# A change to a kernel

A Trainium2 kernel in raw Bass. Each change is traced through the code before it is run; then its result is given, and at the end why.

## The inputs

From the reference program:

~~~python
kernel_name = 'mk_macaron_d1_jaxref_r8_e4ce5d'
~~~

The reference program's inputs, by name, type and shape:

~~~text
L0_attn_x: float32 [2, 512, 256]
L0_attn_ln1_g: float32 [256]
L0_attn_ln1_b: float32 [256]
L0_attn_ln2_g: float32 [256]
L0_attn_ln2_b: float32 [256]
L0_attn_tm_decay: float32 [256]
L0_attn_tm_first: float32 [256]
L0_attn_tm_mk: float32 [1, 1, 256]
L0_attn_tm_mv: float32 [1, 1, 256]
L0_attn_tm_mr: float32 [1, 1, 256]
L0_attn_Wk: float32 [256, 256]
L0_attn_Wv: float32 [256, 256]
L0_attn_Wr: float32 [256, 256]
L0_attn_Wo: float32 [256, 256]
L0_attn_cm_mk: float32 [1, 1, 256]
L0_attn_cm_mr: float32 [1, 1, 256]
L0_attn_Wkey: float32 [1024, 256]
L0_attn_Wval: float32 [256, 1024]
L0_attn_Wcr: float32 [256, 256]
L0_ffn_router_w: float32 [8, 256]
L0_ffn_shared_gate: float32 [176, 256]
L0_ffn_shared_up: float32 [176, 256]
L0_ffn_shared_down: float32 [256, 176]
L0_ffn_w_gate: float32 [8, 176, 256]
L0_ffn_w_up: float32 [8, 176, 256]
L0_ffn_w_down: float32 [8, 256, 176]
~~~

## The kernel

This version passes the check below. Parts that the changes do not touch are left out, as marked.

~~~python
from contextlib import ExitStack
import concourse.bass as bass
import numpy as np
from concourse import mybir
B, S, H = 2, 512, 256
E, I, TOPK = 8, 176, 2
FF = 4 * H
P = 128
T = S // P
KH = H // P
EC = E * I // P
SC = 3
TAIL = I - P
HALF = P // 2
ROUTER_AT = TAIL
QUAD = 32
QUAD_AT = ROUTER_AT // QUAD * QUAD
MC = FF // P
SLOTS = 4
ROWS = 6
LN_OF_PASS = [0, 1, 6, 7]
LN_OF_MIX = [2, 4]
LN_OF_CHAN = [3, 5]
BLOCK_OF_LN = [0, 1, 0, 0, 1, 1, 0, 1]
EPS = 1e-5
NO_HISTORY = -1e38
TINY = 1.1754944e-38
G1, B1, G2, B2, FIRST, MIX_R, MIX_K, MIX_V, CMIX_K, CMIX_R = range(10)
NVEC = 10
def expert_rows(c):
    first = c * P // I
    rows = min((first + 1) * I - c * P, P)
    return first, rows, (first + 1 if rows < P else None)
def ring_steps():
    def experts(j, lo, hi):
        return [("expert", j, c) for c in range(lo, hi)]
    def shared(j, s):
        return [("shared", j, s)]
    def mix(w, b):
        return [(w, b, 0)]
    def key(b, lo, hi):
        return [("key", b, i) for i in range(lo, hi)]
    return (experts(0, 0, 2) + shared(0, 0) + experts(0, 2, 5) + shared(0, 1) + experts(0, 5, 10) + shared(1, 0)
            + experts(0, 10, EC) + shared(1, 1)
            + experts(1, 0, 7)
            + mix("r", 0) + experts(1, 7, 8) + mix("k", 0) + mix("v", 0) + experts(1, 8, EC)
            + key(0, 0, 2) + mix("r", 1) + mix("k", 1) + mix("v", 1) + key(0, 2, 4)
            + key(1, 0, 4) + shared(2, 0)
            + shared(2, 1) + experts(2, 0, 10) + shared(3, 0) + experts(2, 10, EC) + shared(3, 1)
            + experts(3, 0, EC))
RING = ring_steps()
STEP = {step: n for n, step in enumerate(RING)}
ACT_READS = {"shared": 1, "expert": 1, "r": 2, "k": 0, "v": 0, "key": 2}
DVE_READS = {"shared": 1, "expert": 1, "r": 0, "k": 2, "v": 2, "key": 2}
def act_reads(n):
    return sum(ACT_READS[kind] + (kind == "shared" and i == 0) for kind, _, i in RING[:n + 1])
def dve_reads(n):
    return sum(DVE_READS[kind] for kind, _, _ in RING[:n + 1])
def macaron_kernel(nc, x_d, expert_gu_d, expert_down_d, shared_gu_d, shared_down_d,
                   rkv_d, wo_d, cr_d, key_d, val_d, vec_d, ident_d, tie_d, out_d):
    f32, f32r, bf16 = mybir.dt.float32, mybir.dt.float32r, mybir.dt.bfloat16
    ALU, ACT, AX = mybir.AluOpType, mybir.ActivationFunctionType, mybir.AxisListType
    ctx = ExitStack()
    with ctx:
        def sb(name, shape, dt=f32):
            return ctx.enter_context(nc.sbuf_tensor(name, shape, dt))
        def sem(name):
            return ctx.enter_context(nc.semaphore(name))
        expert_gu = sb("expert_gu", [P, EC, 2, KH, P], bf16)
        expert_down = sb("expert_down", [P, EC, H], bf16)
        shared_gu_hi = sb("shared_gu_hi", [P, SC, KH, P], f32r)
        shared_gu_lo = sb("shared_gu_lo", [P, SC, KH, P], f32r)
        shared_down_hi = sb("shared_down_hi", [P, 2, H], f32r)
        shared_down_lo = sb("shared_down_lo", [P, 2, H], f32r)
        r_w = sb("r_w", [P, KH, H])
        kv_hi = sb("kv_hi", [P, 2, KH, H], f32r)
        kv_lo = sb("kv_lo", [P, 2, KH, H], f32r)
        wo_w = sb("wo_w", [P, KH, H])
        cr_w = sb("cr_w", [P, KH, H])
        key_hi = sb("key_hi", [P, KH, FF], f32r)
        key_lo = sb("key_lo", [P, KH, FF], f32r)
        val_hi = sb("val_hi", [P, MC, H], f32r)
        val_lo = sb("val_lo", [P, MC, H], f32r)
        vec = sb("vec", [P, NVEC, KH])
        first_rel = sb("first_rel", [P, KH])
        ident = sb("ident", [P, P])
        ident_bf = sb("ident_bf", [P, P], bf16)
        tie = sb("tie", [P, E, E])
        minus_half = sb("minus_half", [P, T])
        X = sb("X", [P, B, T, H])
        X1 = sb("X1", [P, B, T, H])
        X2 = sb("X2", [P, B, T, H])
        normed = sb("normed", [P, B, T, H])
        stats = sb("stats", [P, 8, T, 6])
        mv = sb("mv", [P, 8, T, 2])
        var_eps = sb("var_eps", [P, 8, 2, T])
        rstd = sb("rstd", [P, 8, 2, T])
        offset = sb("offset", [P, B, T])
        actT_hi = sb("actT_hi", [P, B, KH, S], f32r)
        actT_lo = sb("actT_lo", [P, B, KH, S], f32r)
        actT_bf = sb("actT_bf", [P, B, KH, S], bf16)
        hT = sb("hT", [P, KH, S + 1])
        delta = sb("delta", [P, KH, S])
        mixed = sb("mixed", [P, 3, KH, S])
        row_max = sb("row_max", [P, B, T])
        shifted = sb("shifted", [P, B, T, E])
        sig_neg = sb("sig_neg", [P, B, T, E])
        weight = sb("weight", [P, B, T, E])
        row_sum = sb("row_sum", [P, B, T])
        row_inv = sb("row_inv", [P, B, T])
        pair = sb("pair", [P, T, E, E])
        beats = sb("beats", [P, T, E, E])
        rank = sb("rank", [P, T, E])
        comb = sb("comb", [P, T, E, 32], bf16)
        combT = sb("combT", [P, 2, S], bf16)
        comb_rows = sb("comb_rows", [P, ROWS, S], bf16)
        sig_bf = sb("sig_bf", [P, 2, S], bf16)
        inner = sb("inner", [P, EC, S], bf16)
        ww_rel = sb("ww_rel", [P, KH, S])
        e2 = sb("e2", [P, KH, S])
        e2_inv = sb("e2_inv", [P, KH, S])
        sig_r = sb("sig_r", [P, KH, S])
        silu_hi = sb("silu_hi", [P, SLOTS, S], f32r)
        silu_lo = sb("silu_lo", [P, SLOTS, S], f32r)
        key_stage = mixed[:, 0:2, :, :].rearrange("p a k s -> p (a k s)")
        val_stage = mixed[:, 1:3, :, :].rearrange("p a k s -> p (a k s)")
        shared_gu = sig_r[:].rearrange("p k s -> p (k s)")[:, 0:SC * KH * P]
        cr_in = e2_inv
        logitsT = delta[:, 0, :]
        sig_f = cr_in
        shared_down = e2[:, 0, 0:2 * H]
        shared_tail = [silu_hi[:, 2 * b, :] for b in range(B)]
        shared_main_hi = [silu_hi[:, 2 * b + 1, :] for b in range(B)]
        shared_main_lo = [silu_lo[:, 2 * b + 1, :] for b in range(B)]
        key_in = e2
        kv_stage = ww_rel[:].rearrange("p k s -> p (k s)")
        kv_in_hi = [[actT_hi[:, b], silu_hi[:, 0:KH]] for b in range(B)]
        kv_in_lo = [[actT_lo[:, b], silu_lo[:, 0:KH]] for b in range(B)]
        sig_cr = inner[:, 3:7, :].rearrange("p c s -> p (c s)").bitcast(f32).rearrange("p (t h) -> p t h", h=H)
        sig_key = inner[:, EC - 4:EC, :].rearrange("p c s -> p (c s)").bitcast(f32).rearrange("p (n s) -> p n s", s=S)
        rwkv = ww_rel
        bank = [ctx.enter_context(nc.psum_tensor(f"bank{n}", [P, S], f32)) for n in range(8)]
        OUT, TR = 4, 6
        def comb_all(j, c):
            return comb_rows[:, (j * EC + c) % ROWS, :]
        def ring_bank(n, side):
            return bank[2 * side + n % 2]
        def tok(n, t):
            return bank[n + t // 2][:, (t % 2) * H:(t % 2 + 1) * H]
        def pair_of(buf, q):
            return buf[:, 2 * q:2 * q + 2, :].rearrange("p t h -> p (t h)")
        x0_loaded = [sem(f"x0_loaded{h}") for h in range(2)]
        x1_loaded = sem("x1_loaded")
        ident_loaded = sem("ident_loaded")
        consts_loaded = sem("consts_loaded")
        shared_loaded = sem("shared_loaded")
        shared_down_loaded = sem("shared_down_loaded")
        GROUPS = [(0, 2), (2, 5), (5, 8), (8, 11)]
        gu_loaded = [sem(f"gu_loaded{n}") for n in range(len(GROUPS))]
        down_loaded = sem("down_loaded")
        kv_loaded = sem("kv_loaded")
        r_loaded = sem("r_loaded")
        wo_loaded = sem("wo_loaded")
        cr_loaded = sem("cr_loaded")
        key_loaded = sem("key_loaded")
        val_loaded = sem("val_loaded")
        stored = sem("stored")
        consts_ready = sem("consts_ready")
        shared_lo_ready = sem("shared_lo_ready")
        bn_done = sem("bn_done")
        aggr_done = sem("aggr_done")
        var_ready = sem("var_ready")
        normed_ready = sem("normed_ready")
# ... lines 174 to 179 left out
        dve_read_ring = sem("dve_read_ring")
# ... lines 181 to 203 left out
        kv_w_hi_ready = sem("kv_w_hi_ready")
# ... lines 205 to 222 left out
        val_lo_ready = sem("val_lo_ready")
        kv_w_lo_ready = sem("kv_w_lo_ready")
        x12_ready = sem("x12_ready")
        chan_done = sem("chan_done")
# ... lines 227 to 229 left out
        ring_filled = sem("ring_filled")
# ... lines 231 to 236 left out
        def x_half(b, h):
            return x_d[b].rearrange("(t p) h -> p t h", p=P)[:, 2 * h:2 * h + 2, :]
        @block.sync
        def _(sp):
# ... lines 241 to 245 left out
            sp.dma_start(X[:, 1, :, :], x_d[1].rearrange("(t p) h -> p t h", p=P)).then_inc(x1_loaded, 16)
            sp.dma_start(vec[:, :, :], vec_d).then_inc(consts_loaded, 16)
            sp.dma_start(tie[:, :, :], tie_d).then_inc(consts_loaded, 16)
            sp.wait_ge(gu_loaded[1], 16)
# ... lines 250 to 264 left out
        def _(pool):
            g = nc.gpsimd
            def inv_std(q, halves=range(2)):
                for h in halves:
                    tiles = slice(2 * h, 2 * h + 2)
                    pool.wait_ge(var_ready, 2 * q + h + 1)
                    g.tensor_tensor(rstd[:, q, 0, tiles], var_eps[:, q, 0, tiles], minus_half[:, tiles],
                                    ALU.pow).then_inc(rstd_ready, 1)
                if q in LN_OF_MIX:
                    g.tensor_tensor(rstd[:, q, 1, :], var_eps[:, q, 1, :], minus_half[:, :],
                                    ALU.pow).then_inc(inner_rstd_ready, 1)
            def half_residual(j):
                b = j % 2
                for h in range(2):
                    pool.wait_ge(normed_ready, T * LN_OF_PASS[j] + 2 * h + 2)
                    g.tensor_tensor(pair_of(X1[:, b], h), pair_of(normed[:, b], h),
                                    minus_half[:, 0:1].broadcast_to([P, 2 * H]), ALU.mult).then_inc(halved, 1)
                    pool.wait_ge(halved, 2 * (j - 1) + h + 1)
                    g.tensor_tensor(pair_of(X[:, b], h), pair_of(X[:, b], h), pair_of(X1[:, b], h),
                                    ALU.subtract).then_inc(half_residual_ready, 1)
            firsts = [0]
            def broadcast_comb(j, lo, hi, norms):
# ... lines 287 to 294 left out
                for c in range(lo, hi):
                    if j * EC + c >= ROWS:
                        pool.wait_ge(inner_ready, j * EC + c - ROWS + 1)
                    low, rows, high = expert_rows(c)
                    def row(e):
                        return combT[32 * (e % 4):32 * (e % 4) + 1, e // 4, :]
# ... lines 301 to 309 left out
            def split_key_weights():
                kh, kl = (w[:, :, :].rearrange("p k m -> p (k m)") for w in (key_hi, key_lo))
                for n in range(4):
                    cols = slice(n * S, (n + 1) * S)
                    pool.wait_ge(key_w_hi_ready, n + 1)
                    g.tensor_tensor(kl[:, cols], key_stage[:, cols], kh[:, cols].bitcast(f32),
                                    ALU.subtract).then_inc(key_w_lo_ready, 1)
            def split_value_weights():
                pool.wait_ge(val_hi_ready, 1)
                vh, vl = (w[:, :, :].rearrange("p m h -> p (m h)") for w in (val_hi, val_lo))
                for n in range(4):
                    cols = slice(n * S, (n + 1) * S)
                    g.tensor_tensor(vl[:, cols], val_stage[:, cols], vh[:, cols].bitcast(f32),
                                    ALU.subtract).then_inc(val_lo_ready, 1)
            def split_kv_weights():
                for w in range(2):
                    pool.wait_ge(kv_w_hi_ready, w + 1)
                    g.tensor_tensor(kv_lo[:, w].rearrange("p k m -> p (k m)"), kv_stage[:, w * KH * H:(w + 1) * KH * H],
                                    kv_hi[:, w].rearrange("p k m -> p (k m)").bitcast(f32),
                                    ALU.subtract).then_inc(kv_w_lo_ready, 1)
            def split_shared(j, s):
                if s == 0 and j == 1:
# ... lines 332 to 341 left out
            def r_over_b(b):
                for k in range(KH):
                    pool.wait_ge(e2_ready, 4 * b + 2 * k + 2)
                    g.tensor_tensor(e2_inv[:, k, :], e2_inv[:, k, :], sig_r[:, k, :], ALU.mult).then_inc(gain_ready, 1)
            def add_x1(b):
                pool.wait_ge(normed_ready, T * (LN_OF_CHAN[b] + 1))
                g.tensor_tensor(X2[:, b], X1[:, b], X2[:, b], ALU.add).then_inc(x12_ready, 1)
            def add_channel_mix(b):
                for q in range(2):
                    pool.wait_ge(y_ready, 2 * b + q + 1)
                    pool.wait_ge(x12_ready, b + 1)
                    g.tensor_tensor(pair_of(X[:, b], q), pair_of(sig_cr, q), pair_of(X2[:, b], q),
                                    ALU.add).then_inc(chan_done, 1)
# ... lines 355 to 395 left out
        def _(act):
            a = nc.scalar.activation
            def filled(n, side):
                act.wait_ge(ring_filled, 2 * n + side + 1)
            def copy_actT(j):
                for k in range(KH):
                    act.wait_ge(transposed, KH * LN_OF_PASS[j] + k + 1)
                    a(actT_bf[:, j % 2, k, :], bank[TR + k][:, :], ACT.Copy).then_inc(actT_bf_ready, 1)
                for k in range(KH):
                    a(actT_hi[:, j % 2, k, :], bank[TR + k][:, :], ACT.Copy).then_inc(actT_copied, 1)
            def copy_hi(j, k):
                act.wait_ge(transposed, KH * LN_OF_PASS[j] + k + 1)
                a(actT_hi[:, j % 2, k, :], bank[TR + k][:, :], ACT.Copy).then_inc(actT_copied, 1)
            def copy_bf(j, k):
                act.wait_ge(actT_lo_ready, KH * j + k + 1)
                a(actT_bf[:, j % 2, k, :], bank[TR + k][:, :], ACT.Copy).then_inc(actT_bf_ready, 1)
            def copy_hT(i, gain, offset, chunks=range(KH)):
                for k in chunks:
                    act.wait_ge(transposed, KH * (i + 2) + k + 1)
                    if i in (1, 3):
                        act.wait_ge(mixed_ready, 3 * (i + 1))
                    if i == 2:
                        act.wait_ge(cr_in_ready, KH)
                    a(hT[:, k, 1:S + 1], bank[TR + k][:, :], ACT.Identity, bias=vec[:, offset, k:k + 1],
                      scale=vec[:, gain, k:k + 1]).then_inc(hT_copied, 1)
            def keep_inner_norm(q):
                b = BLOCK_OF_LN[q]
                act.wait_ge(offset_ready, b + 1)
                for t in range(T):
                    a(X2[:, b, t, :], X1[:, b, t, :], ACT.Identity, bias=offset[:, b, t:t + 1],
                      scale=rstd[:, q, 1, t:t + 1]).then_inc(n2_ready, 1)
            def exp_logits(j):
                act.wait_ge(shift_ready, j + 1)
                a(sig_neg[:, j % 2], shifted[:, j % 2], ACT.Sigmoid, scale=-1.0)
                a(weight[:, j % 2], shifted[:, j % 2], ACT.Sigmoid).then_inc(exp_ready, 1)
            def copy_combT(j):
                act.wait_ge(combT_made, j + 1)
                if j:
                    act.wait_ge(bcast_ready, j * EC)
                a(combT[:].rearrange("p h s -> p (h s)"), bank[TR + 1][:, :].bitcast(bf16),
                  ACT.Copy).then_inc(combT_ready, 1)
            def sigmoid_used(n):
                if n >= 2:
                    act.wait_ge(dve_read_ring, dve_reads(n - 2))
            def expert(j, c):
                n = STEP["expert", j, c]
                filled(n, 0)
                sigmoid_used(n)
                a(sig_bf[:, n % 2, :], ring_bank(n, 0)[:, :], ACT.Sigmoid).then_inc(act_read_ring, 1)
            def shared(j, s):
                n = STEP["shared", j, s]
                filled(n, 0)
                if j:
                    act.wait_ge(shared_inner_lo_ready, 2 * j - 1 + s)
                if s == 0:
                    a(logitsT[QUAD_AT:QUAD_AT + QUAD, :], ring_bank(n, 1)[QUAD_AT:QUAD_AT + QUAD, :],
                      ACT.Copy).then_inc(act_read_ring, 1)
                    a(sig_f[HALF:P, s, :], ring_bank(n, 1)[0:HALF, :], ACT.Sigmoid).then_inc(act_read_ring, 1)
                else:
                    a(sig_f[:, s, :], ring_bank(n, 0)[:, :], ACT.Sigmoid).then_inc(act_read_ring, 1)
            def round_shared(j, s):
                n = STEP["shared", j, s]
                act.wait_ge(dve_read_ring, dve_reads(n))
                if s == 0:
                    a(shared_tail[j % 2][HALF:P, :], sig_f[HALF:P, s, :], ACT.Copy)
                    a(shared_tail[j % 2][0:HALF, :], sig_f[HALF:P, s, :], ACT.Copy).then_inc(shared_inner_hi_ready, 1)
                else:
                    a(shared_main_hi[j % 2], sig_f[:, s, :], ACT.Copy).then_inc(shared_inner_hi_ready, 1)
            def r_sigmoid(b):
                n = STEP["r", b, 0]
                if b:
                    act.wait_ge(gain_ready, KH * b)
                for k in range(KH):
                    filled(n, k)
                    a(sig_r[:, k, :], ring_bank(n, k)[:, :], ACT.Sigmoid).then_inc(act_read_ring, 1)
            def k_exp(b):
                n = STEP["k", b, 0]
                if b == 0:
                    act.wait_ge(shared_inner_lo_ready, 4)
                for k in range(KH):
                    act.wait_ge(dve_read_ring, dve_reads(n) - KH + k + 1)
                    a(e2[:, k, :], ww_rel[:, k, :], ACT.Exp).then_inc(e2_ready, 1)
                    a(e2_inv[:, k, :], ww_rel[:, k, :], ACT.Exp, scale=-1.0).then_inc(e2_ready, 1)
            def cr_sigmoid(b):
                for q in range(2):
                    act.wait_ge(cr_made, 2 * b + q + 1)
                    if b:
                        act.wait_ge(chan_done, 2 * b)
                    a(pair_of(sig_cr, q), bank[TR + q][:, :], ACT.Sigmoid).then_inc(sig_cr_ready, 1)
            def round_kv_in(b, w):
                if b:
                    act.wait_ge(val_step, 1)
                for k in range(KH):
                    act.wait_ge(mixed_ready, 6 * b + KH * (w + 1) + k + 1)
                    a(kv_in_hi[b][w][:, k, :], mixed[:, w + 1, k, :], ACT.Copy).then_inc(kv_in_hi_ready, 1)
            def round_key_in(b):
                for k in range(KH):
                    act.wait_ge(key_in_ready, KH * b + k + 1)
                    a(actT_hi[:, b, k, :], key_in[:, k, :], ACT.Copy).then_inc(key_in_hi_ready, 1)
            def key(b, i):
                n = STEP["key", b, i]
                if (b, i) > (0, 0):
                    act.wait_ge(silu_lo_ready, b * MC + 2 * i)
                for side in range(2):
                    m = 2 * i + side
                    filled(n, side)
                    a(sig_key[:, m % 2, :], ring_bank(n, side)[:, :], ACT.Sigmoid).then_inc(act_read_ring, 1)
                for side in range(2):
                    m = 2 * i + side
                    act.wait_ge(dve_read_ring, dve_reads(n) - 1 + side)
                    a(silu_hi[:, m % SLOTS, :], sig_key[:, side, :], ACT.Copy).then_inc(silu_hi_ready, 1)
            def round_key_weights(n):
                act.wait_ge(key_loaded, 16)
                cols = slice(n * S, (n + 1) * S)
                a(key_hi[:].rearrange("p k m -> p (k m)")[:, cols], key_stage[:, cols], ACT.Copy).then_inc(key_w_hi_ready, 1)
            act.wait_ge(consts_ready, 2)
            a(sig_neg[:, 0, 0, 0:1], hT[:, 0, 0:1], ACT.Sigmoid)
            act.wait_ge(shared_loaded, 16)
            a(shared_gu_hi[:].rearrange("p s k m -> p (s k m)"), shared_gu, ACT.Copy).then_inc(shared_hi_ready, 1)
            def experts(j, lo, hi):
                for c in range(lo, hi):
                    expert(j, c)
            copy_actT(0)
            experts(0, 0, 2)
            act.wait_ge(shared_down_loaded, 16)
            a(shared_down_hi[:].rearrange("p s h -> p (s h)"), shared_down, ACT.Copy).then_inc(shared_down_hi_ready, 1)
            shared(0, 0)
            experts(0, 2, 4)
            exp_logits(0)
            round_shared(0, 0)
            round_key_weights(0)
            expert(0, 4)
            for n in range(1, 4):
                round_key_weights(n)
            shared(0, 1)
            expert(0, 5)
            copy_combT(0)
            expert(0, 6)
            copy_hi(1, 0)
            expert(0, 7)
            copy_hi(1, 1)
            expert(0, 8)
            round_shared(0, 1)
            copy_bf(1, 0)
            expert(0, 9)
            copy_bf(1, 1)
            shared(1, 0)
            expert(0, 10)
            round_shared(1, 0)
            exp_logits(1)
            shared(1, 1)
            round_shared(1, 1)
            act.wait_ge(val_loaded, 16)
            a(val_hi[:].rearrange("p m h -> p (m h)"), val_stage, ACT.Copy).then_inc(val_hi_ready, 1)
            act.wait_ge(kv_loaded, 16)
            for w in range(2):
                a(kv_hi[:, w].rearrange("p k m -> p (k m)"), kv_stage[:, w * KH * H:(w + 1) * KH * H],
                  ACT.Copy).then_inc(kv_w_hi_ready, 1)
            copy_combT(1)
            experts(1, 0, 3)
            copy_hT(0, G1, B1, [0])
            expert(1, 3)
            copy_hT(0, G1, B1, [1])
            experts(1, 4, 7)
            round_kv_in(0, 0)
            round_kv_in(0, 1)
            r_sigmoid(0)
            expert(1, 7)
            keep_inner_norm(2)
            k_exp(0)
            experts(1, 8, EC)
            copy_hT(1, G2, B2)
            round_key_in(0)
            cr_sigmoid(0)
            key(0, 0)
            key(0, 1)
            copy_hT(2, G1, B1)
            round_kv_in(1, 0)
            round_kv_in(1, 1)
            keep_inner_norm(4)
            r_sigmoid(1)
            k_exp(1)
            key(0, 2)
            key(0, 3)
            copy_hT(3, G2, B2)
            round_key_in(1)
            key(1, 0)
            cr_sigmoid(1)
            key(1, 1)
            key(1, 2)
            copy_actT(2)
            key(1, 3)
            shared(2, 0)
            round_shared(2, 0)
            exp_logits(2)
            shared(2, 1)
            experts(2, 0, 2)
            round_shared(2, 1)
            expert(2, 2)
            copy_combT(2)
            experts(2, 3, 6)
            copy_hi(3, 0)
            expert(2, 6)
            copy_hi(3, 1)
            expert(2, 7)
            copy_bf(3, 0)
            expert(2, 8)
            copy_bf(3, 1)
            expert(2, 9)
            shared(3, 0)
            expert(2, 10)
            round_shared(3, 0)
            exp_logits(3)
            shared(3, 1)
            round_shared(3, 1)
            copy_combT(3)
            experts(3, 0, EC)
        @block.vector
        def _(dve):
            v = nc.vector
            def filled(n, side):
                dve.wait_ge(ring_filled, 2 * n + side + 1)
            PARTS = 9
            def take_stats(q, src, tiles=range(T)):
                b = BLOCK_OF_LN[q]
                for t in tiles:
                    v.bn_stats(stats[:, q, t, :], src[:, b, t, :]).then_inc(bn_done, 1)
                for t in tiles:
                    dve.wait_ge(bn_done, T * q + t + 1)
                    v.bn_aggr(mv[:, q, t, :], stats[:, q, t, :]).then_inc(aggr_done, 1)
            def finish_half(q, h):
                tiles = slice(2 * h, 2 * h + 2)
                dve.wait_ge(aggr_done, T * q + 2 * h + 2)
                var = mv[:, q, tiles, 1]
                if q in LN_OF_MIX:
                    v.tensor_scalar(var_eps[:, q, 1, tiles], var, EPS, None, ALU.add)
                    v.tensor_scalar(var_eps[:, q, 0, tiles], var, 1.0 + EPS, EPS * EPS,
                                    ALU.mult, ALU.add).then_inc(var_ready, 1)
                else:
                    v.tensor_scalar(var_eps[:, q, 0, tiles], var, EPS, None, ALU.add).then_inc(var_ready, 1)
            def norm_half(q, src, h):
                b = BLOCK_OF_LN[q]
                dve.wait_ge(rstd_ready, 2 * q + h + 1)
                for t in (2 * h, 2 * h + 1):
                    v.tensor_scalar(normed[:, b, t, :], src[:, b, t, :], mv[:, q, t, 0:1], rstd[:, q, 0, t:t + 1],
                                    ALU.subtract, ALU.mult).then_inc(normed_ready, 1)
            def norm(q, src):
                for h in range(2):
                    norm_half(q, src, h)
            def inner_offset(q):
                dve.wait_ge(inner_rstd_ready, LN_OF_MIX.index(q) + 1)
                v.scalar_tensor_tensor(offset[:, BLOCK_OF_LN[q], :], mv[:, q, :, 0], -1.0, rstd[:, q, 1, :],
                                       ALU.mult, ALU.mult).then_inc(offset_ready, 1)
            def split_actT(j, chunks=range(KH)):
                for k in chunks:
                    dve.wait_ge(actT_copied, KH * j + k + 1)
                    v.tensor_tensor(actT_lo[:, j % 2, k, :], bank[TR + k][:, :],
                                    actT_hi[:, j % 2, k, :].bitcast(f32), ALU.subtract).then_inc(actT_lo_ready, 1)
            def shift_logits(j):
                b = j % 2
                dve.wait_ge(logits_made, j + 1)
                at = ROUTER_AT - QUAD_AT
                logits = bank[TR][:, 0:T * QUAD].rearrange("p (t q) -> p t q", q=QUAD)[:, :, at:at + E]
                v.tensor_reduce(row_max[:, b, :], logits, AX.X, ALU.max).then_inc(max_ready, 1)
                dve.wait_ge(max_ready, j + 1)
                v.tensor_tensor(shifted[:, b], logits, row_max[:, b, :].unsqueeze(2).broadcast_to([P, T, E]),
                                ALU.subtract).then_inc(shift_ready, 1)
# ... lines 663 to 694 left out
            def expert(j, c):
                n = STEP["expert", j, c]
                dve.wait_ge(act_read_ring, act_reads(n))
                filled(n, 1)
                v.tensor_tensor(inner[:, c, :], sig_bf[:, n % 2, :], ring_bank(n, 1)[:, :],
                                ALU.mult).then_inc(dve_read_ring, 1)
            def shared(j, s):
                n = STEP["shared", j, s]
                dve.wait_ge(act_read_ring, act_reads(n))
                filled(n, 1)
                rows = slice(HALF, P) if s == 0 else slice(0, P)
                v.tensor_tensor(sig_f[rows, s, :], sig_f[rows, s, :], ring_bank(n, 1)[rows, :],
                                ALU.mult).then_inc(dve_read_ring, 1)
            def split_shared(j, s):
                dve.wait_ge(shared_inner_hi_ready, 2 * j + s + 1)
                rows = slice(HALF, P) if s == 0 else slice(0, P)
                hi = (shared_main_hi if s else shared_tail)[j % 2][rows, :]
                lo = (shared_main_lo if s else shared_tail)[j % 2][rows, :]
                v.tensor_tensor(lo, sig_f[rows, s, :], hi.bitcast(f32), ALU.subtract).then_inc(shared_inner_lo_ready, 1)
            def times_comb(j, lo, hi=None):
                for c in range(lo, lo + 1 if hi is None else hi):
                    dve.wait_ge(bcast_ready, j * EC + c + 1)
                    dve.wait_ge(dve_read_ring, dve_reads(STEP["expert", j, c]))
                    v.tensor_tensor(inner[:, c, :], inner[:, c, :], comb_all(j, c), ALU.mult).then_inc(inner_ready, 1)
            def half_residual(j, q):
                b = j % 2
                dve.wait_ge(normed_ready, T * LN_OF_PASS[j] + 2 * q + 2)
                v.scalar_tensor_tensor(pair_of(X[:, b], q), pair_of(normed[:, b], q), 0.5, pair_of(X[:, b], q),
                                       ALU.mult, ALU.add).then_inc(own_residual_ready, 1)
            def finish_ffn(j, q):
                b = j % 2
                dve.wait_ge(down_made, 2 * j + q + 1)
                if j in (0, 3):
                    dve.wait_ge(own_residual_ready, (j == 3) * 2 + q + 1)
                else:
                    dve.wait_ge(half_residual_ready, 2 * (j - 1) + q + 1)
                v.scalar_tensor_tensor(pair_of(X1[:, b], q), bank[OUT + q][:, :], 0.5,
                                       pair_of(X[:, b], q), ALU.mult, ALU.add).then_inc(ffn_done, 1)
                if j < 2:
                    dve.wait_ge(ffn_done, 2 * j + q + 1)
                    take_stats(LN_OF_MIX[j], X1, (2 * q, 2 * q + 1))
                    finish_half(LN_OF_MIX[j], q)
            deltas = [0]
            def take_delta(chunks=range(KH)):
                for k in chunks:
                    deltas[0] += 1
                    dve.wait_ge(hT_copied, deltas[0])
                    v.tensor_tensor(delta[:, k, :], hT[:, k, 1:S + 1], hT[:, k, 0:S], ALU.subtract).then_inc(delta_ready, 1)
            def mix_into(dst, m, k):
                return v.scalar_tensor_tensor(dst, delta[:, k, :], vec[:, m, k:k + 1], hT[:, k, 0:S], ALU.mult, ALU.add)
            def mix(b, w):
                if b == 0 and w == 0:
                    dve.wait_ge(key_w_lo_ready, 4)
                if b:
                    dve.wait_ge(ring_filled, 2 * STEP["rkv"[w], b - 1, 0] + 2)
                for k in range(KH):
                    dve.wait_ge(delta_ready, KH * 2 * b + k + 1)
                    mix_into(mixed[:, w, k, :], (MIX_R, MIX_K, MIX_V)[w], k).then_inc(mixed_ready, 1)
            def split_kv_in(b, w):
                for k in range(KH):
                    dve.wait_ge(kv_in_hi_ready, (2 * b + w) * KH + k + 1)
                    v.tensor_tensor(kv_in_lo[b][w][:, k, :], mixed[:, w + 1, k, :],
                                    kv_in_hi[b][w][:, k, :].bitcast(f32), ALU.subtract).then_inc(kv_in_lo_ready, 1)
            def key_part(b):
                n = STEP["k", b, 0]
                if b:
                    dve.wait_ge(wo_made, 2 * b)
                for k in range(KH):
                    filled(n, k)
                    v.tensor_scalar(ww_rel[:, k, :], ring_bank(n, k)[:, :], first_rel[:, k:k + 1], 0.0,
                                    ALU.add, ALU.min).then_inc(dve_read_ring, 1)
            def wkv_part(b):
                n = STEP["v", b, 0]
                for k in range(KH):
                    filled(n, k)
                    dve.wait_ge(e2_ready, 4 * b + 2 * k + 1)
                    v.tensor_tensor(e2[:, k, :], e2[:, k, :], ring_bank(n, k)[:, :], ALU.mult).then_inc(dve_read_ring, 1)
                for k in range(KH):
                    dve.wait_ge(dve_read_ring, dve_reads(n) - KH + k + 1)
                    dve.wait_ge(gain_ready, KH * b + k + 1)
                    v.tensor_tensor(rwkv[:, k, :], e2[:, k, :], e2_inv[:, k, :], ALU.mult).then_inc(rwkv_ready, 1)
            def add_time_mix(b, q):
                dve.wait_ge(wo_made, 2 * b + q + 1)
                dve.wait_ge(n2_ready, T * (b + 1))
                v.tensor_tensor(pair_of(X2[:, b], q), bank[TR + q][:, :], pair_of(X2[:, b], q),
                                ALU.add).then_inc(x2_ready, 1)
                dve.wait_ge(x2_ready, 2 * b + q + 1)
                take_stats(LN_OF_CHAN[b], X2, (2 * q, 2 * q + 1))
                finish_half(LN_OF_CHAN[b], q)
            def mix_key(b):
                for k in range(KH):
                    dve.wait_ge(delta_ready, KH * (2 * b + 1) + k + 1)
                    mix_into(key_in[:, k, :], CMIX_K, k).then_inc(key_in_ready, 1)
            def mix_cr(b):
                if b:
                    dve.wait_ge(cr_made, 2 * b)
                for k in range(KH):
                    dve.wait_ge(delta_ready, KH * (2 * b + 1) + k + 1)
                    mix_into(cr_in[:, k, :], CMIX_R, k).then_inc(cr_in_ready, 1)
            def split_key_in(b):
                for k in range(KH):
                    dve.wait_ge(key_in_hi_ready, KH * b + k + 1)
                    v.tensor_tensor(actT_lo[:, b, k, :], key_in[:, k, :], actT_hi[:, b, k, :].bitcast(f32),
                                    ALU.subtract).then_inc(key_in_lo_ready, 1)
            def key_silu(b, i, split=True):
                n = STEP["key", b, i]
                for side in range(2):
                    m = 2 * i + side
                    dve.wait_ge(act_read_ring, act_reads(n) - 1 + side)
                    b0, i0 = (b, i - SLOTS // 2) if i >= SLOTS // 2 else (b - 1, i + SLOTS // 2)
                    if b0 >= 0 and i0 == MC // 2 - 1:
                        dve.wait_ge(val_made, 2 * b0 + 2)
                    elif b0 >= 0:
                        dve.wait_ge(val_step, (MC // 2 - 1) * b0 + i0 + 1)
                    v.tensor_tensor(sig_key[:, side, :], sig_key[:, side, :], ring_bank(n, side)[:, :],
                                    ALU.mult).then_inc(dve_read_ring, 1)
                if split:
                    split_silu(b, i)
            def split_silu(b, i):
                for side in range(2):
                    m = 2 * i + side
                    dve.wait_ge(silu_hi_ready, b * MC + m + 1)
                    v.tensor_tensor(silu_lo[:, m % SLOTS, :], sig_key[:, side, :],
                                    silu_hi[:, m % SLOTS, :].bitcast(f32), ALU.subtract).then_inc(silu_lo_ready, 1)
            def gate_value(b, q):
                dve.wait_ge(val_made, 2 * b + q + 1)
                dve.wait_ge(sig_cr_ready, 2 * b + q + 1)
                s = pair_of(sig_cr, q)
                v.tensor_tensor(s, s, bank[OUT + q][:, :], ALU.mult).then_inc(y_ready, 1)
            def finish_chan(b, q):
                dve.wait_ge(chan_done, 2 * b + q + 1)
                take_stats(LN_OF_PASS[2 + b], X, (2 * q, 2 * q + 1))
                finish_half(LN_OF_PASS[2 + b], q)
            def experts(j, lo, hi):
                for c in range(lo, hi):
                    expert(j, c)
# ... lines 831 to 850 left out
            v.tensor_copy(ident_bf[:, :], ident[:, :]).then_inc(consts_ready, 1)
            v.tensor_scalar(first_rel[:, :], vec[:, FIRST, :], -NO_HISTORY, None, ALU.add).then_inc(consts_ready, 1)
            shared(0, 0)
            dve.wait_ge(consts_ready, 5)
            expert(0, 2)
            shift_logits(0)
            half_residual(0, 0)
            expert(0, 3)
            combine_weights(0, 0, 4)
            expert(0, 4)
            combine_weights(0, 4, PARTS)
            shared(0, 1)
            expert(0, 5)
            norm(1, X)
            expert(0, 6)
            split_shared(0, 0)
            split_actT(1, [0])
            expert(0, 7)
            split_actT(1, [1])
            experts(0, 8, 10)
            split_shared(0, 1)
            times_comb(0, 0, 4)
            shared(1, 0)
            expert(0, 10)
            shift_logits(1)
            times_comb(0, 4, 8)
            shared(1, 1)
            times_comb(0, 8, EC)
            combine_weights(1, 0, PARTS)
            half_residual(0, 1)
            finish_ffn(0, 0)
            finish_ffn(0, 1)
            expert(1, 0)
            norm_half(2, X1, 0)
            expert(1, 1)
            norm_half(2, X1, 1)
            expert(1, 2)
            inner_offset(2)
            take_delta([0])
            expert(1, 3)
            take_delta([1])
            expert(1, 4)
            mix(0, 0)
            expert(1, 5)
            mix(0, 1)
            expert(1, 6)
            mix(0, 2)
            split_kv_in(0, 0)
            expert(1, 7)
            split_kv_in(0, 1)
            times_comb(1, 0, 3)
            key_part(0)
            times_comb(1, 3, 7)
            wkv_part(0)
            experts(1, 8, 10)
            times_comb(1, 7, 9)
            add_time_mix(0, 0)
            add_time_mix(0, 1)
            expert(1, 10)
            times_comb(1, 9, EC)
            norm(3, X2)
            finish_ffn(1, 0)
            take_delta()
            mix_cr(0)
            mix_key(0)
            split_key_in(0)
            finish_ffn(1, 1)
            key_silu(0, 0)
            norm(4, X1)
            inner_offset(4)
            key_silu(0, 1)
            take_delta()
            mix(1, 0)
            mix(1, 1)
            mix(1, 2)
            split_kv_in(1, 0)
            split_kv_in(1, 1)
            key_part(1)
            wkv_part(1)
            key_silu(0, 2)
            add_time_mix(1, 0)
            add_time_mix(1, 1)
            key_silu(0, 3, split=False)
            norm(5, X2)
            split_silu(0, 3)
            take_delta()
            mix_cr(1)
            mix_key(1)
            split_key_in(1)
            gate_value(0, 0)
            gate_value(0, 1)
            key_silu(1, 0)
            finish_chan(0, 0)
            finish_chan(0, 1)
            norm(6, X)
            key_silu(1, 1)
            key_silu(1, 2)
            split_actT(2)
            key_silu(1, 3)
            shared(2, 0)
            gate_value(1, 0)
            shift_logits(2)
            gate_value(1, 1)
            combine_weights(2, 0, 4)
            finish_chan(1, 0)
            combine_weights(2, 4, 6)
            shared(2, 1)
            expert(2, 0)
            combine_weights(2, 6, PARTS)
            expert(2, 1)
            finish_chan(1, 1)
            expert(2, 2)
            norm_half(7, X, 0)
            expert(2, 3)
            norm_half(7, X, 1)
            experts(2, 4, 6)
            split_actT(3, [0])
            expert(2, 6)
            split_actT(3, [1])
            experts(2, 7, 10)
            times_comb(2, 0, 6)
            shared(3, 0)
            expert(2, 10)
            shift_logits(3)
            times_comb(2, 6, EC)
            shared(3, 1)
            combine_weights(3, 0, PARTS)
            split_shared(3, 0)
            split_shared(3, 1)
            finish_ffn(2, 0)
# ... lines 981 to 983 left out
            experts(3, 0, 6)
            times_comb(3, 0, 3)
            for c in range(6, EC):
                expert(3, c)
                times_comb(3, c - 3)
            times_comb(3, 8, EC)
            finish_ffn(3, 0)
            finish_ffn(3, 1)
        @block.tensor
        def _(pe):
# ... lines 994 to 1012 left out
            def transpose_ln(q):
                b = BLOCK_OF_LN[q]
                if q in (1, 2, 7):
                    pe.wait_ge(shift_ready, {1: 1, 2: 2, 7: 3}[q])
                    pe.wait_ge(combT_ready, {1: 1, 2: 2, 7: 3}[q])
                if q in (3, 5):
                    pe.wait_ge(x2_ready, q - 1)
                if q in (4, 6):
                    pe.wait_ge(sig_cr_ready, q - 2)
                for k in range(KH):
                    for t in range(T):
                        if k == 0:
                            pe.wait_ge(normed_ready, T * q + t + 1)
                        last = nc.tensor.transpose(bank[TR + k][:, t * P:(t + 1) * P],
                                                   normed[:, b, t, k * P:(k + 1) * P], ident[:, :])
                    last.then_inc(transposed, 1)
            def transpose_logits(j):
                rows = slice(QUAD_AT, QUAD_AT + QUAD)
                pe.wait_ge(act_read_ring, act_reads(STEP["shared", j, 0]) - 1)
                pe.wait_ge(actT_lo_ready, KH * (j + 1))
                pe.wait_ge(actT_bf_ready, KH * (j + 1))
                for t in range(T):
                    last = nc.tensor.transpose(bank[TR][:, t * QUAD:(t + 1) * QUAD], logitsT[rows, t * P:(t + 1) * P],
                                               ident[rows, rows])
                last.then_inc(logits_made, 1)
            def transpose_comb(j):
                pe.wait_ge(comb_ready, j + 1)
                comb_out = bank[TR + 1][:, :].bitcast(bf16)
                for h in range(2):
                    for t in range(T):
                        src = comb[:, t, 4 * h:4 * h + 4, :].rearrange("p e c -> p (e c)")
                        last = nc.tensor.transpose(comb_out[:, h * S + t * P:h * S + (t + 1) * P], src, ident_bf[:, :])
                last.then_inc(combT_made, 1)
            def split_product(out, w_hi, w_lo, x_hi, x_lo):
                for k in range(KH):
                    for i, (w, x) in enumerate(((w_hi, x_hi), (w_hi, x_lo), (w_lo, x_hi))):
                        last = mm(out, w(k), x(k), start=(k == 0 and i == 0), stop=(k == KH - 1 and i == 2))
                return last
            def expert(j, c):
                n = STEP["expert", j, c]
                if j == 0 and c in [lo for lo, _ in GROUPS]:
                    pe.wait_ge(gu_loaded[[lo for lo, _ in GROUPS].index(c)], 16)
                pe.wait_ge(actT_bf_ready, KH * (j + 1))
                for side in range(2):
                    ring_free(n, side)
                    for k in range(KH):
                        last = mm(ring_bank(n, side)[:, :], expert_gu[:, c, side, k, :], actT_bf[:, j % 2, k, :],
                                  start=(k == 0), stop=(k == KH - 1))
                    last.then_inc(ring_filled, 1)
            def shared(j, s):
                n = STEP["shared", j, s]
                pe.wait_ge(actT_lo_ready, KH * (j + 1))
                for side in range(2) if s else [1]:
                    ring_free(n, side)
                    chunk = 1 + side if s else 0
                    split_product(ring_bank(n, side)[:, :],
                                  lambda k: shared_gu_hi[:, chunk, k, :], lambda k: shared_gu_lo[:, chunk, k, :],
                                  lambda k: actT_hi[:, j % 2, k, :], lambda k: actT_lo[:, j % 2, k, :],
                                  ).then_inc(ring_filled, 1 if s else 2)
            def down(j, q):
                for t in (2 * q, 2 * q + 1):
                    down_tile(j, t)
# ... lines 1075 to 1098 left out
            def rkv(w, b):
                n = STEP["rkv"[w], b, 0]
                if w == 0:
                    if b == 0:
                        pe.wait_ge(r_loaded, 16)
                    pe.wait_ge(mixed_ready, 6 * b + KH)
                else:
                    pe.wait_ge(kv_w_lo_ready, w)
                    pe.wait_ge(kv_in_lo_ready, (2 * b + w) * KH)
                for m in range(KH):
                    ring_free(n, m)
                    ms = slice(m * P, (m + 1) * P)
                    if w == 0:
                        for k in range(KH):
                            last = mm(ring_bank(n, m)[:, :], r_w[:, k, ms], mixed[:, 0, k, :],
                                      start=(k == 0), stop=(k == KH - 1))
                    else:
                        last = split_product(ring_bank(n, m)[:, :],
                                             lambda k: kv_hi[:, w - 1, k, ms], lambda k: kv_lo[:, w - 1, k, ms],
                                             lambda k: kv_in_hi[b][w - 1][:, k, :], lambda k: kv_in_lo[b][w - 1][:, k, :])
                    last.then_inc(ring_filled, 1)
            def project_out(b):
                if b == 0:
                    pe.wait_ge(wo_loaded, 16)
                pe.wait_ge(rwkv_ready, KH * (b + 1))
                pe.wait_ge(hT_copied, KH * (2 * b + 1))
                for t in range(T):
                    for k in range(KH):
                        last = mm(tok(TR, t), rwkv[:, k, t * P:(t + 1) * P], wo_w[:, k, :],
                                  start=(k == 0), stop=(k == KH - 1))
                    if t % 2:
                        last.then_inc(wo_made, 1)
# ... lines 1131 to 1141 left out
            def key(b, i):
                n = STEP["key", b, i]
                if b == 0 and i == 0:
                    pe.wait_ge(key_w_lo_ready, 4)
                pe.wait_ge(key_in_lo_ready, KH * (b + 1))
                for side in range(2):
                    ring_free(n, side)
                    ms = slice((2 * i + side) * P, (2 * i + side + 1) * P)
                    split_product(ring_bank(n, side)[:, :], lambda k: key_hi[:, k, ms], lambda k: key_lo[:, k, ms],
                                  lambda k: actT_hi[:, b, k, :], lambda k: actT_lo[:, b, k, :]).then_inc(ring_filled, 1)
# ... lines 1152 to 1158 left out
                for q in range(2):
                    for m in (2 * i, 2 * i + 1):
                        if q == 0:
                            pe.wait_ge(silu_lo_ready, b * MC + m + 1)
                        for t in (2 * q, 2 * q + 1):
                            x_hi, x_lo = (x[:, m % SLOTS, t * P:(t + 1) * P] for x in (silu_hi, silu_lo))
                            for n, (x, w) in enumerate(((x_hi, val_hi), (x_hi, val_lo), (x_lo, val_hi))):
                                last = mm(tok(OUT, t), x, w[:, m, :], start=(m == 0 and t % 2 == 0 and n == 0),
                                          stop=(m == MC - 1 and n == 2), skip_group_check=True)
                    if i == MC // 2 - 1:
                        last.then_inc(val_made, 1)
                    elif q == 1:
                        last.then_inc(val_step, 1)
            def experts(j, lo, hi):
                for c in range(lo, hi):
                    expert(j, c)
            pe.wait_ge(consts_ready, 1)
            zeros = comb[:].rearrange("p t e c -> p (t e c)")
            for _ in range(10):
                mm(bank[0][:, :], zeros[:, 0:P], zeros[:, 0:S], start=True, stop=True)
            pe.wait_ge(ident_loaded, 16)
            transpose_ln(0)
            experts(0, 0, 2)
            pe.wait_ge(shared_lo_ready, 1)
            shared(0, 0)
            expert(0, 2)
            transpose_logits(0)
            experts(0, 3, 5)
            shared(0, 1)
            expert(0, 5)
            pe.wait_ge(consts_ready, 5)
            transpose_comb(0)
            expert(0, 6)
            transpose_ln(1)
            experts(0, 7, 10)
            shared(1, 0)
            expert(0, 10)
            transpose_logits(1)
            shared(1, 1)
            down(0, 0)
            down_tile(0, 2)
            transpose_comb(1)
            down_tile(0, 3)
            experts(1, 0, 3)
            transpose_ln(2)
            experts(1, 3, 7)
            rkv(0, 0)
            expert(1, 7)
            rkv(1, 0)
            rkv(2, 0)
            experts(1, 8, 10)
            project_out(0)
            expert(1, 10)
            down(1, 0)
            transpose_ln(3)
            down(1, 1)
            chan_r(0)
            key(0, 0)
            key(0, 1)
            value(0, 0)
            transpose_ln(4)
            value(0, 1)
            for w in range(3):
                rkv(w, 1)
            key(0, 2)
            project_out(1)
            key(0, 3)
            value(0, 2)
            transpose_ln(5)
            value(0, 3)
            chan_r(1)
            key(1, 0)
            key(1, 1)
            value(1, 0)
            key(1, 2)
            transpose_ln(6)
            key(1, 3)
            value(1, 1)
            value(1, 2)
            shared(2, 0)
            value(1, 3)
            transpose_logits(2)
            shared(2, 1)
            experts(2, 0, 3)
            transpose_comb(2)
            experts(2, 3, 6)
            transpose_ln(7)
            experts(2, 6, 10)
            shared(3, 0)
            expert(2, 10)
            transpose_logits(3)
            shared(3, 1)
            down(2, 0)
            down_tile(2, 2)
            transpose_comb(3)
            down_tile(2, 3)
            experts(3, 0, EC)
            down(3, 0)
            down(3, 1)
def _channels_first(w):
    w = np.ascontiguousarray(w.T)
    return np.ascontiguousarray(w.reshape(w.shape[0] // P, P, w.shape[1]).transpose(1, 0, 2))
def kernel(**inputs):
# ... lines 1262 to 1280 left out
    arrays = {
# ... lines 1282 to 1290 left out
        "val": _channels_first(a["attn_Wval"]).reshape(P, -1),
        "vec": np.stack(vectors).transpose(2, 0, 1),
        "ident": np.eye(P, dtype=np.float32),
        "tie": np.broadcast_to(tie, (P, E, E)),
# ... lines 1295 to 1297 left out
    args = [nc.dram_tensor(n, v.shape, mybir.dt.from_np(v.dtype), kind="ExternalInput").ap() for n, v in arrays.items()]
    args.append(nc.dram_tensor("result", (B, S, H), mybir.dt.float32, kind="ExternalOutput").ap())
# ... lines 1300 to 1303 left out
~~~

## The check

Each version is built for the chip and then run in the instruction-level simulator with its race detector on. The run must end, and the outputs must be finite and agree with the reference within bounds. A version can fail by a data race, a semaphore race, a deadlock, NaN or inf, wrong values, a read of memory that it has not written, or a refusal by the build. The simulator fills memory that was never written with NaN and refuses most reads of bytes that still belong to an earlier tile.

## Change 1, to the kernel above

~~~diff
--- before.py
+++ after.py
@@ -17,7 +17,7 @@
 QUAD_AT = ROUTER_AT // QUAD * QUAD
 MC = FF // P
 SLOTS = 4
-ROWS = 6
+ROWS = 8
 LN_OF_PASS = [0, 1, 6, 7]
 LN_OF_MIX = [2, 4]
 LN_OF_CHAN = [3, 5]
@@ -120,6 +120,7 @@
         e2 = sb("e2", [P, KH, S])
         e2_inv = sb("e2_inv", [P, KH, S])
         sig_r = sb("sig_r", [P, KH, S])
+        table_probe = sb("table_probe", [P, B])
         silu_hi = sb("silu_hi", [P, SLOTS, S], f32r)
         silu_lo = sb("silu_lo", [P, SLOTS, S], f32r)
         key_stage = mixed[:, 0:2, :, :].rearrange("p a k s -> p (a k s)")
@@ -468,6 +469,8 @@
                 for k in range(KH):
                     filled(n, k)
                     a(sig_r[:, k, :], ring_bank(n, k)[:, :], ACT.Sigmoid).then_inc(act_read_ring, 1)
+            def load_exp_table(b):
+                a(table_probe[:, b:b + 1], vec[:, G1, 0:1], ACT.Exp)
             def k_exp(b):
                 n = STEP["k", b, 0]
                 if b == 0:
@@ -558,10 +561,11 @@
             copy_hT(0, G1, B1, [1])
             experts(1, 4, 7)
             round_kv_in(0, 0)
-            round_kv_in(0, 1)
             r_sigmoid(0)
             expert(1, 7)
+            round_kv_in(0, 1)
             keep_inner_norm(2)
+            load_exp_table(0)
             k_exp(0)
             experts(1, 8, EC)
             copy_hT(1, G2, B2)
@@ -574,6 +578,7 @@
             round_kv_in(1, 1)
             keep_inner_norm(4)
             r_sigmoid(1)
+            load_exp_table(1)
             k_exp(1)
             key(0, 2)
             key(0, 3)
@@ -757,6 +762,8 @@
                                     kv_in_hi[b][w][:, k, :].bitcast(f32), ALU.subtract).then_inc(kv_in_lo_ready, 1)
             def key_part(b):
                 n = STEP["k", b, 0]
+                if b == 0:
+                    dve.wait_ge(kv_w_lo_ready, 2)
                 if b:
                     dve.wait_ge(wo_made, 2 * b)
                 for k in range(KH):
@@ -769,7 +776,9 @@
                     filled(n, k)
                     dve.wait_ge(e2_ready, 4 * b + 2 * k + 1)
                     v.tensor_tensor(e2[:, k, :], e2[:, k, :], ring_bank(n, k)[:, :], ALU.mult).then_inc(dve_read_ring, 1)
-                for k in range(KH):
+            def rwkv_part(b, chunks=range(KH)):
+                n = STEP["v", b, 0]
+                for k in chunks:
                     dve.wait_ge(dve_read_ring, dve_reads(n) - KH + k + 1)
                     dve.wait_ge(gain_ready, KH * b + k + 1)
                     v.tensor_tensor(rwkv[:, k, :], e2[:, k, :], e2_inv[:, k, :], ALU.mult).then_inc(rwkv_ready, 1)
@@ -898,16 +907,17 @@
             split_kv_in(0, 0)
             expert(1, 7)
             split_kv_in(0, 1)
-            times_comb(1, 0, 3)
             key_part(0)
-            times_comb(1, 3, 7)
+            times_comb(1, 0, 5)
             wkv_part(0)
-            experts(1, 8, 10)
-            times_comb(1, 7, 9)
+            rwkv_part(0, [0])
+            expert(1, 8)
+            rwkv_part(0, [1])
+            experts(1, 9, EC)
+            times_comb(1, 5, 10)
             add_time_mix(0, 0)
+            times_comb(1, 10, EC)
             add_time_mix(0, 1)
-            expert(1, 10)
-            times_comb(1, 9, EC)
             norm(3, X2)
             finish_ffn(1, 0)
             take_delta()
@@ -927,6 +937,7 @@
             split_kv_in(1, 1)
             key_part(1)
             wkv_part(1)
+            rwkv_part(1)
             key_silu(0, 2)
             add_time_mix(1, 0)
             add_time_mix(1, 1)
@@ -1206,9 +1217,8 @@
             expert(1, 7)
             rkv(1, 0)
             rkv(2, 0)
-            experts(1, 8, 10)
+            experts(1, 8, EC)
             project_out(0)
-            expert(1, 10)
             down(1, 0)
             transpose_ln(3)
             down(1, 1)
~~~

### Trace

1. Hunks in order.
 - `ROWS` 6→8: `comb_rows` shape, `comb_all` slot, and the `inner_ready` wait in `broadcast_comb`.
 - New SBUF `table_probe` [P, 2], f32.
 - New ACT helper `load_exp_table(b)`: reads `vec`, writes `table_probe`.
 - ACT: `round_kv_in(0, 1)` moves behind `r_sigmoid(0)` and `expert(1, 7)`. The probe goes before `k_exp(0)`, and a second before `k_exp(1)`.
 - DVE `key_part`: new wait `kv_w_lo_ready` ≥ 2 for b == 0.
 - DVE `wkv_part` loses its second loop to `rwkv_part(b, chunks)`.
 - DVE schedule of block 0: `times_comb(1, …)`, `rwkv_part`, experts 8 to 10 and `add_time_mix` reordered. Block 1 calls `rwkv_part(1)`.
 - PE: `expert(1, 10)` before `project_out(0)`.

2. Space, in bytes per partition. Expert weights 11264 + 5632 = 16896. Shared 6144 + 4096 → 27136. r, kv, wo, cr 2048 + 8192 + 4096 → 41472. key and val 32768 → 74240. vec to minus_half 1128 → 75368. X, X1, X2, normed 32768 → 108136. Statistics and offset 1568 → 109704. actT 20480 → 130184. hT, delta, mixed 20488 → 150672. Routing small buffers 864 + 2176 → 153712. comb and combT 4096 → 157808. comb_rows 8 × 1024 = 8192 → 166000. sig_bf and inner 13312 → 179312. ww_rel, e2, e2_inv, sig_r 16384 → 195696. silu 16384 → 212080. Probe 8 → 212088. The Trainium skill's SBUF page gives about 208 KiB usable. That leaves about 700 bytes. Rounding the odd small buffers to 32 bytes costs roughly 100, so it fits.

3. Ring of 8 rows. The slot is `(j * EC + c) % ROWS` and the wait is `pool.wait_ge(inner_ready, j * EC + c - ROWS + 1)`. For j = 0, c = 8, slot 0 waits for 1, the product that read slot 0. For j = 1, c = 0, index 11, slot 3 waits for 4, i.e. index 3. For j = 1, c = 10, index 21, slot 5 waits for 14, i.e. index 13, slot 5. `times_comb` increments `inner_ready` in index order on one engine, so each slot is free when rewritten. The body of `broadcast_comb` is partly left out.

4. Probe operands. `a(table_probe[:, b:b + 1], vec[:, G1, 0:1], ACT.Exp)` reads one f32 column and writes one. Is `vec` loaded? `copy_hT(0, G1, B1, [0])` earlier on the same queue already used `vec[:, gain, k:k + 1]` behind `transposed` and thus behind the DVE, which computes `first_rel` from `vec` early. The second call writes another column, and nothing reads either. ACT takes Exp from SBUF legally.

5. ACT move. `round_kv_in(0, 1)` waits `mixed_ready` 5 and 6, then writes `silu_hi[:, 0:2]` with `kv_in_hi_ready` 3 and 4. Those slots held block 0's shared pieces, read by `down(0)`. `mix(0, 2)` follows `finish_ffn(0, 1)` on the DVE, which waited `down_made` 2, so the write is later still. Can the new order cycle? DVE runs `split_kv_in(0, 0)` on 1 and 2, then `expert(1, 7)`, then `split_kv_in(0, 1)` on 3 and 4. ACT's `r_sigmoid(0)` needs `rkv(0, 0)`, which needs `mixed_ready` 2. ACT's `expert(1, 7)` needs the DVE reads through step n−2, expert (1, 6), done before `mix(0, 2)`. PE's `rkv(1, 0)` needs `kv_in_lo_ready` 2 and `rkv(2, 0)` needs 4. Nothing points backward. A later read of `mixed[:, 2]` is also guarded: `mix(1, 2)` waits for `ring_filled` of v, which stands behind `kv_in_lo_ready` 4.

6. `key_part(0)` writes `ww_rel`, which is `kv_stage`. With `times_comb(1, 0, 3)` gone from in front, its `bcast_ready` waits 12 to 14 go too. Chunk 1 is the w = 1 weight half, which `rkv(1, 0)` does not cover (it waits for 1). Would Pool's second subtract still be reading? The new `dve.wait_ge(kv_w_lo_ready, 2)` covers it, and ACT's reading too, since Pool waited for `kv_w_hi_ready` 2. Any cycle through this wait? `rkv(2, 0)` already needed 2; whether Pool reaches the split without `times_comb(1, 0)` rests on hidden call order. Broadcasts up to j = 1, c = 7 need only `inner_ready` 11, and ACT issues the kv rounding before `copy_combT(1)`.

7. `e2` and `e2_inv` writes by `k_exp(0)`: they follow `shared_inner_lo_ready` 4 and `key_part`'s increments. `e2[:, 0]` was the shared-down stage, whose split sits among left-out Pool lines; the DVE had already waited `consts_ready` 5, and `key_part` now waits on late Pool work.

8. DVE ring counts. RING has r, e7, k, v, e8, e9, e10, key. DVE increments are e7 (1), `key_part` (2), `wkv_part` (2), e8, e9, e10: the same order, so `dve_reads` remains exact. `rwkv_part` increments only `rwkv_ready`. Its k = 1 trip waits `dve_read_ring` ≥ dve_reads(v), which e8 can only raise further on the same in-order queue.

9. `rwkv_part(0, [0])` waits `gain_ready` 1, from Pool's `r_over_b` after `e2_ready` 2. That means both exps of chunk 0 have finished reading `ww_rel[:, 0]`, so overwriting it as `rwkv` is ordered; chunk 1 likewise needs 2 and 4. If Pool finishes broadcasts before `r_over_b`, c = 10 needs `inner_ready` 14; five products give 16. If some of the first five broadcasts come behind `r_over_b`, that function needs only `k_exp(0)`, which needs `key_part(0)`, earlier on DVE. Both orders progress.

10. PE move. `expert(1, 10)` needs a bank last used by e8. DVE's e8 follows `rwkv_part(0, [0])` and precedes `[1]`; ACT's e8 follows `k_exp(0)`. Neither needs `project_out(0)`. `project_out(0)` waits `rwkv_ready` 2, given after e8. The DVE then runs e9 and e10, whose matmuls precede `project_out`, and only then `add_time_mix(0, 0)` waits `wo_made` 1. Banks: e10 uses 0 to 3, `project_out` 6 and 7, so no overlap. `ring_free` is left out, but the step order it counts is unchanged.

11. `times_comb(1, 5, 10)` now precedes `add_time_mix(0, 0)`, and c = 10 precedes `add_time_mix(0, 1)`. Each waits `dve_reads` of its expert, and experts 8 to 10 are behind it. Could Pool hold broadcasts 9 or 10 behind an `inv_std(3)` that needs `add_time_mix`? The old order would have allowed that; the `norms` argument and the Pool schedule are left out, so it cannot be asserted. `inner` slots 3 to 10 become `sig_cr` and `sig_key` only after `chan_r(0)` and `key(0, 0)`, behind `down(1, 1)` on PE.

12. Block 1: `wkv_part(1)` then `rwkv_part(1)` is the old sequence verbatim, with n redefined inside `rwkv_part`.

13. Weighing: no printed line gives a race, a stale read or a cycle. The riskiest access is `key_part(0)` writing `ww_rel` over the weight stage, closed by `dve.wait_ge(kv_w_lo_ready, 2)`. The remaining doubt is a deadlock through the unseen Pool order. A pass is forecast.

Verdict before the run: it passes the check (chance of passing: 85 in 100).

### Result

The version passed the check.

## Why change 1 passed

A near version failed with a data race:

~~~text
RaceCondition: Single-core race (core 0)
WRITE(ww_rel) without proper synchronization with prior op READ(ww_rel) which is Pool instruction #51, but this WRITE is only synchronized with Pool instructions through #50.
Prior Instruction I-165 :  PL TensorTensor wait:S[kv_w_hi_ready]>=2 out=[dt.float32r@kv_lo_set+512:[[1024, 128], [1, 512]]] in=[dt.float32@ww_rel_set+512:[[1024, 128], [1, 512]], dt.float32@kv_hi_set+512:[[1024, 128], [1, 512]]] op=AluOpType.subtract  update:S[kv_w_lo_ready]++1
[cut]
~~~

From that version to this one:

~~~diff
--- before.py
+++ after.py
@@ -763,4 +763,6 @@
             def key_part(b):
                 n = STEP["k", b, 0]
+                if b == 0:
+                    dve.wait_ge(kv_w_lo_ready, 2)
                 if b:
                     dve.wait_ge(wo_made, 2 * b)
@@ -775,5 +777,7 @@
                     dve.wait_ge(e2_ready, 4 * b + 2 * k + 1)
                     v.tensor_tensor(e2[:, k, :], e2[:, k, :], ring_bank(n, k)[:, :], ALU.mult).then_inc(dve_read_ring, 1)
-                for k in range(KH):
+            def rwkv_part(b, chunks=range(KH)):
+                n = STEP["v", b, 0]
+                for k in chunks:
                     dve.wait_ge(dve_read_ring, dve_reads(n) - KH + k + 1)
                     dve.wait_ge(gain_ready, KH * b + k + 1)
@@ -907,9 +911,12 @@
             times_comb(1, 0, 5)
             wkv_part(0)
-            experts(1, 8, EC)
+            rwkv_part(0, [0])
+            expert(1, 8)
+            rwkv_part(0, [1])
+            experts(1, 9, EC)
             times_comb(1, 5, 10)
             add_time_mix(0, 0)
+            times_comb(1, 10, EC)
             add_time_mix(0, 1)
-            times_comb(1, 10, EC)
             norm(3, X2)
             finish_ffn(1, 0)
@@ -931,4 +938,5 @@
             key_part(1)
             wkv_part(1)
+            rwkv_part(1)
             key_silu(0, 2)
             add_time_mix(1, 0)
~~~

The tightest place is `key_part(0)`. `kv_stage` is `ww_rel` under another name, and its second half, columns 512 to 1023, is both `ww_rel[:, 1, :]` and the w = 1 operand of Pool's `split_kv_weights`. In the starting kernel `times_comb(1, 0, 3)` stood ahead of `key_part(0)`. Its `bcast_ready` waits 12 to 14 likely ordered the DVE behind that subtract, although Pool's call order is left out.

The change moves those waits behind `key_part(0)`. What remains is `filled(n, k)` for step k, and `rkv(1, 0)` stands behind only `kv_w_lo_ready` 1. The near version's message shows this gap. The prior READ is Pool #51, the subtract with `wait:S[kv_w_hi_ready]>=2` reading `ww_rel_set+512`, and the WRITE is ordered only through #50, likely the w = 0 subtract. The message does not print the writer; it is likely the k = 1 `tensor_scalar` of `key_part(0)`.

`dve.wait_ge(kv_w_lo_ready, 2)` is met only by #51's own increment. The rule comes from the message and the code: a write on another engine needs a wait that proves the last reader complete. The Trainium skill likewise treats engines as unsynchronised except through semaphores. The simulator pass shows nothing about a chip run, which was not run.

The trace in hindsight. The forecast was right. Step 6 decided it: it named the w = 1 half, saw that `rkv(1, 0)` waits for 1 only, listed the lost waits 12 to 14 and closed on the new wait for 2.

Step 10 is false where it says "e10 uses 0 to 3": expert (1, 10) is step 28 of `RING`, so `ring_bank` gives banks 0 and 2. The conclusion, no overlap with banks 6 and 7, stands. The 212088 byte total, the `inner_ready` values 4 and 14 and the product count 16 recount correctly.

Steps 3, 6, 7, 9, 10 and 11 leaned partly on left-out Pool lines or `ring_free`. The pass settles that Pool's hidden order does not deadlock in this build, and that space suffices.

To carry over. When a reorder moves waits from in front of a write to a buffer that also serves as a staging area, find the last reader of each part under its other name and check that a remaining wait proves that reader complete, not just the one before it.
